# A change to a kernel

A Trainium2 kernel in raw Bass. Each change is traced through the code before it is run; then its result is given, and at the end why.

## The inputs

The reference program's inputs, by name, type and shape:

~~~text
L0_attn_x: float32 [16, 512, 128]
L0_attn_W_in: float32 [128, 512]
L0_attn_W_xp: float32 [256, 129]
L0_attn_W_B: float32 [64, 256]
L0_attn_W_C: float32 [64, 256]
L0_attn_W_out: float32 [256, 128]
L0_attn_D: float32 [256]
L0_attn_A_log: float32 []
L0_ffn_Wg: float32 [8, 128]
L0_ffn_ln_scale: float32 [8, 128]
L0_ffn_ln_bias: float32 [8, 128]
L0_ffn_W1: float32 [8, 128, 32]
L0_ffn_b1: float32 [8, 32]
L0_ffn_W2: float32 [8, 32, 128]
L0_ffn_b2: float32 [8, 128]
L1_attn_Wq: float32 [1024, 128]
L1_attn_Wk: float32 [1024, 128]
L1_attn_Wv: float32 [128, 128]
L1_attn_Wdl: float32 [192, 128]
L1_attn_Wdt: float32 [16, 128]
L1_attn_Wout: float32 [128, 128]
L1_attn_A_log: float32 [16]
L1_attn_dt_bias: float32 [16]
L1_attn_Lp: float32 [16, 12]
L1_attn_ln_g: float32 [128]
L1_attn_ln_b: float32 [128]
L1_ffn_wf: float32 [128, 128]
L1_ffn_uf: float32 [128, 128]
L1_ffn_bf: float32 [128]
L1_ffn_wi: float32 [128, 128]
L1_ffn_ui: float32 [128, 128]
L1_ffn_bi: float32 [128]
L1_ffn_wc: float32 [128, 128]
L1_ffn_uc: float32 [128, 128]
L1_ffn_bc: float32 [128]
L1_ffn_wo: float32 [128, 128]
L1_ffn_uo: float32 [128, 128]
L1_ffn_bo: float32 [128]
L1_ffn_in_c: float32 [128]
~~~

## The kernel

This version passes the check below. Parts that the changes do not touch are left out, as marked.

~~~python
import numpy as np
B, T, D = 16, 512, 128
TILES = T // 128
INNER, STATE = 256, 64
E, HID = 8, 32
H, HS, HD = 16, 64, 8
LEVELS = 10
CHUNK = 32
NODES = 32
EPS = 1e-5
BIG = 1e30
def _weight_columns():
# ... lines 13 to 27 left out
    at, out = 0, {}
# ... lines 29 to 32 left out
def build(nc, x, weights, consts, out):
# ... lines 34 to 37 left out
    ACT, ALU, AX = mybir.ActivationFunctionType, mybir.AluOpType, mybir.AxisListType
    wat, wwidth = _offsets(_weight_columns())
    cat, cwidth = _offsets(_const_columns())
    with ExitStack() as ctx:
        def sb(name, cols, dt=fp32, rows=128):
# ... lines 43 to 47 left out
        kept = wat["WinT"][0]
        W = sb("W", kept)
        K = sb("K", cwidth)
        def w(name, a=0, b=None, rows=128):
            at, width = wat[name]
            t = W if at < kept else gx
            at -= 0 if at < kept else kept
            return t[0:rows, at + a:at + (width if b is None else b)]
        def k(name, a=0, b=None, rows=128):
            at, width = cat[name]
            return K[0:rows, at + a:at + (width if b is None else b)]
        def tile(t, n, width=128):
            return t[:, n * width:(n + 1) * width]
        ident = k("ident")
        MB = sb("MB", INNER)
        MC = sb("MC", INNER)
        Mdelta = sb("Mdelta", 128)
        Gh = sb("Gh", H * 128, fp32r)
        Gl = sb("Gl", H * 128, fp32r)
        GT = sb("GT", H * 128)
        gates_xh = sb("gates_xh", 3 * D, fp32r)
        gates_xl = sb("gates_xl", 3 * D, fp32r)
        bias_u = sb("bias_u", 2)
        neg_a0 = sb("neg_a0", 1)
        neg_a1 = sb("neg_a1", H)
        expert_b = sb("expert_b", E * HID, bf16, 32)
        b2_b = sb("b2_b", D, bf16, 32)
        ones = sb("ones", 1)
# ... lines 76 to 86 left out
        xi = sb("xi", 2 * T)
        y = sb("y", 2 * T)
        th = sb("th", 2 * T)
        gelu = sb("gelu", 2 * T)
        lgT = sb("lgT", T, fp32, 32)
        oh = sb("oh", T, fp32, 32)
        ohT = lgT
        lv = sb("lv", 4 * 128 + 64)
        am = lv[0:32, :]
# ... lines 96 to 99 left out
        mv1 = sb("mv1", TILES * 2)
        sm1 = sb("sm1", 2 * TILES)
# ... lines 102 to 117 left out
        gx = sb("gx", H * T)
        pair = sb("pair", TILES * 512)
# ... lines 120 to 123 left out
        rbit = sb("rbit", 5)
# ... lines 125 to 127 left out
        vbd = sb("vbd", TILES * 512)
# ... lines 129 to 140 left out
        WQ, WK = w("Wq"), w("Wk")
# ... lines 142 to 144 left out
        end_hx = free[0:7] + [tile(GT, n, T) for n in range(4)] + [tile(gx, n, T) for n in range(5)]
        end_res = free[7:14] + [tile(vp, n, T) for n in range(4)] + [tile(gx, n, T) for n in range(5, 9)] + [res[:, :]]
# ... lines 147 to 154 stand in the diff
            c0_ps c1_ps ch0_ready ch1_ready yd0_ready yd1_ready z0_ps z1_ps th0_ready th1_ready
            sz0_ready sz1_ready y0_ready y1_ready u0_ps u1_ps g0_ready g1_ready out0_ps x1_ready
            st1_ready mv1_ready ln1_ready r1_ready xn1_ready x1T_ps x1T_ready x1Th_ready x1Tl_ready vdw_ps vdw_ready hx_stored
# ... lines 158 to 164 left out
        R = {n: sem(n) for n in names}
        def later(i, n=0):
            return not (isinstance(i, int) and i == 0 and n == 0)
        def view(ap, spec, **sizes):
            return ap.rearrange(spec, **sizes)
        def spread(ap, shape):
            return ap.broadcast_to(shape)
# ... lines 172 to 180 stand in the diff
            stages(B - 1, None)
# ... lines 182 to 194 stand in the diff
                src = x[j:j + 1] if isinstance(j, int) else x[bass.ds(j, 1)]
                sp.dma_start(view(xin[:, :], "p (a k d) -> p a k d", a=1, d=D),
# ... lines 197 to 199 left out
            def store_hx(i):
                sp.wait_ge(R["vdw_ready"], 4 * i + 4)
                sp.dma_start(view(row(hx_dram, i), "p (k d) -> p k d", d=D),
                             view(vdw[:, :], "p (k c) -> p k c", k=TILES)[:, :, 304:432]).then_inc(R["hx_stored"], 16)
            def store_res(i):
                sp.wait_ge(R["res_ready"], i + 1)
                sp.dma_start(row(res_dram, i), res[:, :]).then_inc(R["res_stored"], 16)
            def load(group):
                for b in range(*GROUPS[group]):
                    sp.dma_start(end_hx[b], row(hx_dram, b)).then_inc(R[f"end_loaded{group}"], 16)
# ... lines 210 to 216 stand in the diff
                    sp.wait_ge(R["hx_stored"], 16 * (B - 1))
# ... lines 218 to 227 stand in the diff
                        sp.wait_ge(R["end_add"], b + 1)
                        sp.dma_start(view(out[b], "(k p) d -> p k d", p=128),
                                     view(end_hx[b], "p (k d) -> p k d", d=D)).then_inc(R["end_stored"], 16)
                sp.wait_ge(R["res_stored"], 16 * (B - 1))
                sp.wait_ge(R["hx_stored"], 16 * B)
                sp.wait_ge(R["m_ps"], 4 * B)
                sp.wait_ge(R["r_ps"], 4 * B)
                load(1)
                sp.wait_ge(R["s_ps"], 4 * B)
                load(2)
                store(0)
# ... lines 239 to 284 stand in the diff
                    pe.wait_ge(R["g0_ready"], 1)
                pe.wait_ge(R["xn_ready"], j + 1)
# ... lines 287 to 292 stand in the diff
                    pe.wait_ge(R["g1_ready"], 1)
                pe.wait_ge(R["xh_ready"], j + 1)
                for n in range(TILES):
                    mm = pe.transpose(tile(P0[1], n), tile(xh, n), ident)
                mm.then_inc(R["xhT_ps"], 1)
            def logits(j):
                if not isinstance(j, int):
                    pe.wait_ge(R["tg_ready"], j - 1)
                elif j == 1:
# ... lines 302 to 307 stand in the diff
                pe.matmul(P0[bank][:, :], lhs, xnT[:, :], start=True, stop=True).then_inc(R[done], 1)
            def scan_x(j):
                project(j, 1, "xhT_ready", j + 1, w("Win", 0, 128), "xi0_ps")
                project(j, 2, "top1_steps", 7 * j + 1, w("Win", 128, 256), "xi1_ps")
            def scan_b(j):
                project(j, 0, "delta_ready", j + 1, MB[:, 0:128], "b0_ps")
                project(j, 1, "xi0_ready", j + 1, MB[:, 128:256], "b1_ps")
            def scan_c(j, q):
                if q == 0:
                    project(j, 2, "xi1_ready", j + 1, MC[:, 0:128], "c0_ps")
                else:
                    project(j, 0, "bx0_ready", j + 1, MC[:, 128:256], "c1_ps")
            def gate_z(j, q):
                if q == 0:
                    project(j, 1, "bx1_ready", j + 1, w("Win", 256, 384), "z0_ps")
                else:
                    project(j, 2, "ch0_ready", j + 1, w("Win", 384, 512), "z1_ps")
            def gate_u(j, q):
# ... lines 326 to 346 left out
            def turn_x1(j):
# ... lines 348 to 352 left out
                for n in range(TILES):
                    mm = pe.transpose(tile(P1[0], n), tile(xn1, n), ident)
                mm.then_inc(R["x1T_ps"], 1)
            def values(j):
# ... lines 357 to 364 left out
                    pe.matmul(P1[(2 + n) % 5][:, 0:VDW], tile(x1T, n), w("Wvdw"), start=True, stop=True)\
                        .then_inc(R["vdw_ps"], 1)
            def heads(i, a, b):
                for h in range(a, b):
                    if h < 4:
                        pe.wait_ge(R["vdw_ready"], 4 * i + h + 1)
                    else:
# ... lines 372 to 379 stand in the diff
            def running_sums(i):
# ... lines 381 to 383 left out
                for n in range(1, TILES):
                    mm = pe.matmul(P1[2][:, H * n:64], spread(ones[:, 0:1], [128, 128]), g[:, 0:64 - H * n],
                                   start=False, stop=(n == TILES - 1))
                mm.then_inc(R["cgT_ps"], 1)
# ... lines 388 to 481 left out
            def project_out(i):
                pe.wait_ge(R["ytT_ready"], i + 1)
                for n in range(TILES):
                    mm = pe.matmul(tile(P1[1], n), tile(ytT, n), w("WoutT"), start=True, stop=True)
                mm.then_inc(R["wo_ps"], 1)
            def recurrence(i, j, n):
# ... lines 488 to 492 left out
                pe.wait_ge(R[free], B if j is None else j + 1)
# ... lines 494 to 498 left out
            def stages(i, j):
                if j is None:
                    for n in range(3):
                        recurrence(i, j, n)
# ... lines 503 to 509 stand in the diff
                    running_sums(i)
# ... lines 511 to 521 stand in the diff
                    cell_out()
                if i is not None:
                    heads(i, 12, 14)
                if j is not None:
# ... lines 526 to 533 stand in the diff
                    pair_scores(i, 0)
# ... lines 535 to 587 left out
            def cell_out():
                pe.wait_ge(R["c_ready"], B)
                pe.wait_ge(R["tf_ready"], B)
# ... lines 591 to 632 stand in the diff
                    .then_inc(R["ln0_steps"], 1)
                act.wait_ge(R["ln0_steps"], 2 * j + 1)
                act.activation(sm0[:, 4:8], sm0[:, 0:4], ACT.Exp, scale=-0.5).then_inc(R["r0_ready"], 1)
                act.wait_ge(R["vr_steps"], 2 * j + 2)
# ... lines 637 to 647 stand in the diff
                act.activation(xhT[:, :], P0[1][:, :], ACT.Copy).then_inc(R["xhT_ready"], 1)
            def delta(j):
# ... lines 650 to 652 left out
                act.activation(sp0[:, :], P0[0][:, :], ACT.Abs).then_inc(R["sp0_steps"], 1)
                act.wait_ge(R["sp0_steps"], 3 * j + 1)
                act.activation(sp0[:, :], sp0[:, :], ACT.Exp, scale=-1.0).then_inc(R["sp0_steps"], 1)
                act.wait_ge(R["sp0_steps"], 3 * j + 2)
                act.activation(sp0[:, :], sp0[:, :], ACT.Ln, bias=1.0).then_inc(R["sp0_steps"], 1)
            def decay(j):
                act.wait_ge(R["delta_ready"], j + 1)
                act.activation(decay0[:, :], decay0[:, :], ACT.Exp, scale=neg_a0[:, 0:1]).then_inc(R["decay0_ready"], 1)
            def xi_copy(j):
                if later(j):
                    act.wait_ge(R["yd1_ready"], j)
# ... lines 664 to 681 stand in the diff
                    .then_inc(R[ln], 1)
                act.wait_ge(R[ln], i + 1)
                act.activation(sm[:, 4:8], sm[:, 0:4], ACT.Exp, scale=-0.5).then_inc(R[done], 1)
            def rstd2(i):
                rstd(i, mv2[:, :], sm2, "mv2_ready", "ln2_ready", "r2_ready")
            def turned1(i):
                if later(i):
                    act.wait_ge(R["lev_ps"], 4 * i)
                act.wait_ge(R["x1T_ps"], i + 1)
                act.activation(x1T[:, :], P1[0][:, :], ACT.Copy).then_inc(R["x1T_ready"], 1)
            def high_part(i):
                if later(i):
                    act.wait_ge(R["g_ps"], i)
                act.wait_ge(R["x1T_ps"], i + 1)
                act.activation(x1Th[:, :], P1[0][:, :], ACT.Copy).then_inc(R["x1Th_ready"], 1)
            def values(i):
# ... lines 698 to 778 left out
            def recurrence(i, n):
                ps, done = (("f_ps", "tf_ready"), ("i_ps", "ti_ready"), ("g_ps", "tg_ready"))[n]
                act.wait_ge(R[ps], i + 1)
                act.activation((tf, ti, tg)[n][:, :], P0[n][:, :], ACT.Tanh, bias=w("gate_b", n, n + 1),
                               scale=(0.5, 0.5, 1.0)[n]).then_inc(R[done], 1)
            def end_tanh(b):
                act.wait_ge(R["end_sum"], b + 1)
                act.activation(end_hx[b], end_hx[b], ACT.Tanh).then_inc(R["end_tanh"], 1)
            def stages(i, j):
# ... lines 788 to 791 left out
                if i is not None:
                    if j is None:
                        gate_logs(i)
                    heads(i, 0, 2)
                    if j is not None:
# ... lines 797 to 803 stand in the diff
                if j is None:
                    gelus()
# ... lines 806 to 810 left out
                if j is not None:
                    delta(j)
                if i is not None:
# ... lines 814 to 821 stand in the diff
                    heads(i, 12, 14)
                    if later(i):
# ... lines 824 to 831 stand in the diff
                    left_halves(i, 0, 2)
# ... lines 833 to 835 left out
# ... lines 836 to 842 stand in the diff
                        end_tanh(b)
                if j is not None:
                    rstd(j, mv1[:, :], sm1, "mv1_ready", "ln1_ready", "r1_ready")
# ... lines 846 to 856 left out
            def after():
                for b in range(*GROUPS[2]):
# ... lines 859 to 918 stand in the diff
                                           rbit[:, level - 1:level], ALU.mult))
                step(dve.scalar_tensor_tensor(own_coef[:, 0:5], ones_to[:, 1:6], -2.0, ones_to[:, 0:5], ALU.mult, ALU.add))
                step(dve.tensor_copy(own_coef[:, 5:6], ones_to[:, 5:6]))
# ... lines 922 to 938 stand in the diff
                last.then_inc(R[mv_ready], 1)
            def normalise(dst, src, mv, r):
                for n in range(TILES):
                    last = dve.tensor_scalar(tile(dst, n), tile(src, n), mv[:, 2 * n:2 * n + 1], r[:, n:n + 1],
                                             ALU.subtract, ALU.mult)
                return last
            def norm0(j):
# ... lines 946 to 955 left out
            def second_norm0(j):
                dve.wait_ge(R["q0_ready"], j + 1)
                dve.tensor_tensor(sm0[:, 24:28], sm0[:, 20:24], sm0[:, 4:8], ALU.mult).then_inc(R["rr_ready"], 1)
                if later(j):
                    dve.wait_ge(R["xhT_ps"], j)
                dve.wait_ge(R["rr_ready"], j + 1)
                normalise(xh, xin, mv0, sm0[:, 24:28]).then_inc(R["xh_ready"], 1)
            def turn_logits(j):
                dve.wait_ge(R["logit_ps"], j + 1)
                dve.transpose(lgT[:, :], P0[2][0:32, :]).then_inc(R["top1_steps"], 1)
# ... lines 966 to 992 left out
            def delta(j):
                dve.wait_ge(R["sp0_steps"], 3 * j + 3)
                if later(j):
                    dve.wait_ge(R["h1_ready"], j)
                dve.scalar_tensor_tensor(decay0[:, :], P0[0][:, :], 0.0, sp0[:, :], ALU.max, ALU.add)\
                    .then_inc(R["delta_ready"], 1)
            def scan_inputs(j):
                if later(j):
                    dve.wait_ge(R["out0_ps"], j)
                for q, bank in ((0, 0), (1, 1)):
                    dve.wait_ge(R[f"b{q}_ps"], j + 1)
                    dve.wait_ge(R[f"xi{q}_ready"], j + 1)
                    dve.tensor_tensor(tile(y, q, T), P0[bank][:, :], tile(xi, q, T), ALU.mult)\
                        .then_inc(R[f"bx{q}_ready"], 1)
# ... lines 1007 to 1028 left out
            def sum0(j):
                dve.wait_ge(R["out0_ps"], j + 1)
                if later(j):
                    dve.wait_ge(R["res_init"], j)
                dve.tensor_tensor(x1[:, :], P0[2][:, :], xin[:, :], ALU.add).then_inc(R["x1_ready"], 1)
            def norm1(i):
                dve.wait_ge(R["x1_ready"], i + 1)
                stats(x1, st1, mv1, "st1_ready", "mv1_ready", i)
                dve.wait_ge(R["r1_ready"], i + 1)
                if later(i):
                    dve.wait_ge(R["skip_ready"], i)
                    dve.wait_ge(R["r_ps"], 4 * i)
                normalise(xn1, x1, mv1, sm1[:, 4:8]).then_inc(R["xn1_ready"], 1)
            def low_part(i):
                dve.wait_ge(R["x1Th_ready"], i + 1)
                dve.tensor_tensor(x1Tl[:, :], x1T[:, :], x1Th[:, :], ALU.subtract).then_inc(R["x1Tl_ready"], 1)
# ... lines 1045 to 1201 left out
            def recurrence(i):
# ... lines 1203 to 1211 left out
                dve.scalar_tensor_tensor(cell[:, :], tf[:, :], 0.5, ti[:, :], ALU.mult, ALU.add).then_inc(R["c_ready"], 1)
            def cell_out():
                dve.wait_ge(R["cp_ps"], 1)
                dve.tensor_tensor(view(c_out[:, :], "p (k d) -> p k d", d=D), view(P0[0][:, :], "p (k d) -> p k d", d=D),
                                  spread(w("bo").unsqueeze(1), [128, TILES, D]), ALU.add).then_inc(R["cp_ready"], 1)
            def end_add(b):
                dve.wait_ge(R["end_tanh"], b + 1)
                if b == B - 1:
# ... lines 1220 to 1230 stand in the diff
                    if later(i):
# ... lines 1232 to 1276 left out
                if i is not None:
                    own_heads(i, 2)
                    level_sum(i, 2)
# ... lines 1280 to 1288 stand in the diff
                if i is not None:
# ... lines 1290 to 1295 left out
            def after():
                for b in range(GROUPS[2][0]):
                    end_add(b)
                attention_out(B - 1)
                stats2(B - 1)
                for b in range(GROUPS[2][0], B - 1):
# ... lines 1302 to 1308 stand in the diff
                pool.wait_ge(R["x1_ready"], j + 1)
                if later(j):
                    pool.wait_ge(R["res_stored"], 16 * j)
# ... lines 1312 to 1318 stand in the diff
                    pool.tensor_tensor(pw, pw, spread(cgt[:, H * n:H * n + H].unsqueeze(2), [128, H, CHUNK]), ALU.subtract)\
                        .then_inc(R["diff_ready"], 1)
            def level_values(i):
# ... lines 1322 to 1324 left out
                at = 0
                for n, runs in enumerate((((0, 5),), ((0, 3), (4, 1)), ((0, 4),), ((0, 3),))):
                    v = view(vdw[:, VDW * n:VDW * n + 128], "p (h e) -> p h e", e=HD)
                    bt = view(beta[:, 80 * n:80 * n + 80], "p (s h) -> p s h", h=H)
                    for slot, count in runs:
                        last = pool.tensor_tensor(view(vp[:, at:at + 128 * count], "p (s h e) -> p s h e", s=count, e=HD),
                                                  spread(v.unsqueeze(1), [128, count, H, HD]),
                                                  spread(bt[:, slot:slot + count].unsqueeze(3), [128, count, H, HD]),
                                                  ALU.mult)
# ... lines 1334 to 1340 stand in the diff
            def finish(i):
                pool.wait_ge(R["n_ready"], i + 1)
                pool.tensor_tensor(view(skip[:, :], "p (k d) -> p k d", d=D), view(skip[:, :], "p (k d) -> p k d", d=D),
                                   spread(w("lng").unsqueeze(1), [128, TILES, D]), ALU.mult).then_inc(R["ng_ready"], 1)
                pool.wait_ge(R["ng_ready"], i + 1)
                pool.tensor_tensor(res[:, :], res[:, :], skip[:, :], ALU.add).then_inc(R["res_ready"], 1)
# ... lines 1347 to 1354 stand in the diff
                    finish(i - 1)
                residual(i)
                keep_skip(i)
                if j is None:
                    pool.wait_ge(R["cp_ready"], 1)
                    for group, (a, b) in enumerate(GROUPS):
# ... lines 1361 to 1367 stand in the diff
def _pack(columns, parts):
    at, width = _offsets(columns)
# ... lines 1370 to 1373 left out
def _consts():
# ... lines 1375 to 1379 left out
    right = np.zeros((128, NODES), np.float32)
    at = 0
    for level in range(5, 0, -1):
        size = 1 << level
        for m in range(CHUNK // size):
            inside = (q // size == m)
            first = q % size < size // 2
# ... lines 1387 to 1401 left out
    expert = np.zeros((8, E * HID), np.float32)
# ... lines 1403 to 1423 left out
    rows = lambda v, n=128: _np.repeat(v.reshape(1, -1), n, 0)
    heads = lambda v: _np.concatenate([_columns_of(v[:H * HS // 2], HS), _columns_of(v[H * HS // 2:], HS)], 0)
# ... lines 1426 to 1458 left out
~~~

## The check

Each version is built for the chip and then run in the instruction-level simulator with its race detector on. The run must end, and the outputs must be finite and agree with the reference within bounds. A version can fail by a data race, a semaphore race, a deadlock, NaN or inf, wrong values, a read of memory that it has not written, or a refusal by the build. The simulator fills memory that was never written with NaN and refuses most reads of bytes that still belong to an earlier tile.

## Change 1, to the kernel above

~~~diff
--- before.py
+++ after.py
@@ -147,8 +147,7 @@
         c_out = sp0
         P0 = [psum(f"p0_{n}") for n in range(3)]
         P1 = [psum(f"p1_{n}") for n in range(5)]
-        names = """loaded heads_loaded folded basis setup_ps setup_ev setup_done G_ps G_ready Gh_ready Gl_ready
-            gates_xh_ready gates_xl_ready
+        names = """ident_loaded front_loaded products_loaded consts_loaded heads_loaded loaded folded setup_ps setup_ev bias_ready G_ps G_ready Gh_ready Gl_ready gates_xh_ready gates_xl_ready
             x_loaded st0_ready mv0_ready ln0_steps r0_ready vr_steps q0_ready rr_ready xn_ready xh_ready
             xnT_ps xhT_ps xnT_ready xhT_ready logit_ps top1_steps ohT_ready delta_ps sp0_steps delta_ready decay0_ready
             xi0_ps xi1_ps xi0_ready xi1_ready b0_ps b1_ps bx0_ready bx1_ready h0_ready h1_ready
@@ -172,9 +171,8 @@
         def head_bank(h):
             return P1[(2 + h) % 5] if h < 4 else P1[(3, 4, 0)[(h - 4) % 3]]
         block = ctx.enter_context(nc.Block())
-        def schedule(eng, stages, before, after):
-            before()
-            stages(None, 0)
+        def schedule(eng, first, stages, after):
+            first()
             stages(0, 1)
             with eng.Fori(1, B - 1) as i:
                 stages(i, i + 1)
@@ -182,13 +180,15 @@
             after()
         @block.sync
         def _(sp):
-            def before():
+            def first():
                 load_x(0)
-                first = wat["Wq"][0]
-                sp.dma_start(gx[:, 0:first - kept], weights[:, kept:first]).then_inc(R["loaded"], 16)
-                sp.dma_start(K[:, :], consts).then_inc(R["loaded"], 16)
-                sp.dma_start(W[:, :], weights[:, 0:kept]).then_inc(R["loaded"], 16)
-                sp.dma_start(gx[:, first - kept:wwidth - kept], weights[:, first:wwidth]).then_inc(R["heads_loaded"], 16)
+                heads, rest, front = wat["Wq"][0], cat["sel6"][0], wat["Wvdw"][0]
+                sp.dma_start(K[:, 0:rest], consts[:, 0:rest]).then_inc(R["ident_loaded"], 16)
+                sp.dma_start(W[:, 0:front], weights[:, 0:front]).then_inc(R["front_loaded"], 16)
+                sp.dma_start(gx[:, 0:heads - kept], weights[:, kept:heads]).then_inc(R["products_loaded"], 16)
+                sp.dma_start(K[:, rest:cwidth], consts[:, rest:cwidth]).then_inc(R["consts_loaded"], 16)
+                sp.dma_start(gx[:, heads - kept:wwidth - kept], weights[:, heads:wwidth]).then_inc(R["heads_loaded"], 16)
+                sp.dma_start(W[:, front:kept], weights[:, front:kept]).then_inc(R["loaded"], 16)
             def load_x(j):
                 if later(j):
                     sp.wait_ge(R["x1_ready"], j)
@@ -210,7 +210,7 @@
                     if b < B - 1:
                         sp.dma_start(end_res[b], row(res_dram, b)).then_inc(R[f"end_loaded{group}"], 16)
             def stages(i, j):
-                if i is not None and j is not None:
+                if j is not None:
                     load_x(j)
                 if j is None:
                     sp.wait_ge(R["res_stored"], 16 * (B - 2))
@@ -218,10 +218,9 @@
                     sp.wait_ge(R["x1_ready"], B)
                     sp.wait_ge(R["u1_ps"], B)
                     load(0)
-                if i is not None:
-                    if later(i):
-                        store_res(i - 1)
-                    store_hx(i)
+                if later(i):
+                    store_res(i - 1)
+                store_hx(i)
             def after():
                 def store(group):
                     for b in range(*GROUPS[group]):
@@ -239,46 +238,84 @@
                 store(1)
                 store(2)
                 sp.wait_ge(R["end_stored"], 16 * B)
-            schedule(sp, stages, before, after)
+            schedule(sp, first, stages, after)
         @block.tensor
         def _(pe):
-            def before():
-                pe.wait_ge(R["loaded"], 48)
-                for n, half in enumerate(("B", "C")):
-                    rows = slice(64 * n, 64 * n + 64)
-                    for q in range(2):
-                        mm = pe.matmul(P0[n][:, 256 * q:256 * q + 256],
-                                       w("WxpT", 128 * q, 128 * q + 128)[rows, :], w("WBC")[rows, :],
-                                       start=True, stop=True)
+            def delta_weights():
+                pe.wait_ge(R["front_loaded"], 16)
+                pe.wait_ge(R["products_loaded"], 16)
+                for q in range(2):
+                    mm = pe.matmul(P1[1][:, 0:128], w("WinT", 128 * q, 128 * q + 128),
+                                   spread(w("wdelta", q, q + 1), [128, 128]), start=(q == 0), stop=(q == 1))
                 mm.then_inc(R["setup_ps"], 1)
+            def expert_bias():
                 for e in range(E):
                     mm = pe.matmul(P1[0][32 * (e % 4):32 * (e % 4) + 32, e // 4:e // 4 + 1],
                                    w("W1", HID * e, HID * e + HID), w("lnb", e, e + 1), start=True, stop=True)
                 mm.then_inc(R["setup_ps"], 1)
-                for q in range(2):
-                    mm = pe.matmul(P1[1][:, 0:128], w("WinT", 128 * q, 128 * q + 128),
-                                   spread(w("wdelta", q, q + 1), [128, 128]), start=(q == 0), stop=(q == 1))
+            def inner_products():
+                for n in range(2):
+                    rows = slice(64 * n, 64 * n + 64)
+                    for q in range(2):
+                        mm = pe.matmul(P1[3 + n][:, 256 * q:256 * q + 256],
+                                       w("WxpT", 128 * q, 128 * q + 128)[rows, :], w("WBC")[rows, :],
+                                       start=True, stop=True)
                 mm.then_inc(R["setup_ps"], 1)
-                pe.wait_ge(R["setup_ev"], 2)
+            def scan_weights():
+                pe.wait_ge(R["setup_ev"], 4)
                 for n in range(2):
                     for q in range(2):
                         mm = pe.matmul(P1[2][:, 256 * n:256 * n + 256], w("WinT", 128 * q, 128 * q + 128),
-                                       tile(xi, n, 512)[:, 256 * q:256 * q + 256], start=(q == 0), stop=(q == 1))
-                mm.then_inc(R["setup_ps"], 1)
-                pe.wait_ge(R["setup_done"], 3)
-            def fold_heads(a, b):
-                pe.wait_ge(R["heads_loaded"], 16)
-                for m in range(a, b):
-                    g, lhs, rhs = m // 2, (WQ, WK)[m % 2], (WK, WQ)[m % 2]
-                    if m >= 5:
-                        pe.wait_ge(R["G_ready"], m - 4)
-                    for a in range(4):
-                        h = 4 * g + a
-                        rows, cols = slice(HS * (h // 8), HS * (h // 8) + HS), slice(D * (h % 8), D * (h % 8) + D)
-                        mm = pe.matmul(P1[m % 5][:, 128 * a:128 * a + 128], lhs[rows, cols], rhs[rows, cols],
-                                       start=True, stop=True)
-                    mm.then_inc(R["G_ps"], 1)
-            def turn_x(j):
+                                       tile(y, n, 512)[:, 256 * q:256 * q + 256], start=(q == 0), stop=(q == 1))
+                    mm.then_inc(R["setup_ps"], 1)
+            def fold_heads(order, m):
+                bank = (0, 1, 3, 4)[order % 4]
+                if order < 4:
+                    pe.wait_ge(R["heads_loaded"], 16)
+                    if order == 0:
+                        pe.wait_ge(R["bias_ready"], 1)
+                    else:
+                        pe.wait_ge(R["setup_ev"], 3 if order == 1 else 4)
+                else:
+                    pe.wait_ge(R["G_ready"], order - 3)
+                g, lhs, rhs = m // 2, (WQ, WK)[m % 2], (WK, WQ)[m % 2]
+                for a in range(4):
+                    h = 4 * g + a
+                    rows, cols = slice(HS * (h // 8), HS * (h // 8) + HS), slice(D * (h % 8), D * (h % 8) + D)
+                    mm = pe.matmul(P1[bank][:, 128 * a:128 * a + 128], lhs[rows, cols], rhs[rows, cols],
+                                   start=True, stop=True)
+                mm.then_inc(R["G_ps"], 1)
+            def first():
+                pe.wait_ge(R["ident_loaded"], 16)
+                turn_xn(0)
+                delta_weights()
+                logits(0)
+                turn_xh(0)
+                pe.wait_ge(R["setup_ev"], 3)
+                deltas(0)
+                expert_bias()
+                inner_products()
+                scan_x(0)
+                fold_heads(0, 0)
+                scan_weights()
+                pe.wait_ge(R["setup_ev"], 5)
+                scan_b(0)
+                pe.wait_ge(R["setup_ev"], 6)
+                scan_c(0, 0)
+                fold_heads(1, 2)
+                scan_c(0, 1)
+                gate_z(0, 0)
+                fold_heads(2, 4)
+                gate_z(0, 1)
+                fold_heads(3, 6)
+                gate_u(0, 0)
+                gate_u(0, 1)
+                out0(0)
+                for g in range(4):
+                    fold_heads(4 + g, 2 * g + 1)
+                turn_x1(0)
+                values(0)
+            def turn_xn(j):
                 if not isinstance(j, int):
                     pe.wait_ge(R["tf_ready"], j - 1)
                 elif j == 1:
@@ -287,6 +324,7 @@
                 for n in range(TILES):
                     mm = pe.transpose(tile(P0[0], n), tile(xn, n), ident)
                 mm.then_inc(R["xnT_ps"], 1)
+            def turn_xh(j):
                 if not isinstance(j, int):
                     pe.wait_ge(R["ti_ready"], j - 1)
                 elif j == 1:
@@ -302,6 +340,7 @@
                     pe.wait_ge(R["x1_ready"], 1)
                 pe.wait_ge(R["xnT_ready"], j + 1)
                 pe.matmul(P0[2][0:32, :], w("WgT"), xnT[:, :], start=True, stop=True).then_inc(R["logit_ps"], 1)
+            def deltas(j):
                 pe.matmul(P0[0][:, :], Mdelta[:, :], xnT[:, :], start=True, stop=True).then_inc(R["delta_ps"], 1)
             def project(j, bank, free, value, lhs, done):
                 pe.wait_ge(R[free], value)
@@ -372,8 +411,8 @@
                         pe.wait_ge(R["gx_copied"], 16 * i + h - 2)
                     if h == 0:
                         pe.wait_ge(R["x1Tl_ready"], i + 1)
-                        if not later(i):
-                            pe.wait_ge(R["Gl_ready"], 1)
+                    if not later(i) and h % 8 == 0:
+                        pe.wait_ge(R["Gl_ready"], h // 8 + 1)
                     pe.matmul(head_bank(h)[:, :], tile(Gl, h), x1Th[:, :], start=True, stop=False)
                     pe.matmul(head_bank(h)[:, :], tile(Gh, h), x1Tl[:, :], start=False, stop=False)
                     pe.matmul(head_bank(h)[:, :], tile(Gh, h), x1Th[:, :], start=False, stop=True).then_inc(R["gx_ps"], 1)
@@ -503,7 +542,8 @@
                 if i is not None:
                     heads(i, 0, 4)
                 if j is not None:
-                    turn_x(j)
+                    turn_xn(j)
+                    turn_xh(j)
                 if i is not None:
                     heads(i, 4, 6)
                     heads(i, 6, 7)
@@ -511,11 +551,10 @@
                     heads(i, 7, 8)
                 if j is not None:
                     logits(j)
+                    deltas(j)
                 if i is not None:
                     left_ends(i)
                     heads(i, 8, 12)
-                else:
-                    fold_heads(0, 5)
                 if j is not None:
                     scan_x(j)
                 else:
@@ -526,8 +565,6 @@
                     scan_b(j)
                 if i is not None:
                     heads(i, 14, H)
-                else:
-                    fold_heads(5, 8)
                 if j is not None:
                     scan_c(j, 0)
                 if i is not None:
@@ -591,42 +628,68 @@
                 for n in range(TILES):
                     mm = pe.matmul(tile(P0[0], n), tile(cell, n), w("uo"), start=True, stop=True)
                 mm.then_inc(R["cp_ps"], 1)
-            schedule(pe, stages, before, lambda: None)
+            schedule(pe, first, stages, lambda: None)
         @block.scalar
         def _(act):
             def logs():
                 act.preload_act_table_set("natural_log_exp_and_others")
             def gelus():
                 act.preload_act_table_set("gelu_and_others")
-            def before():
+            def scan_weights():
+                for n, dst in enumerate((MB, MC)):
+                    act.wait_ge(R["setup_ps"], 4 + n)
+                    act.activation(dst[:, :], P1[2][:, 256 * n:256 * n + 256], ACT.Copy).then_inc(R["setup_ev"], 1)
+            def fold_heads(order, m):
+                act.wait_ge(R["G_ps"], order + 1)
+                act.activation(tile((pair, GT)[m % 2], m // 2, 512), P1[(0, 1, 3, 4)[order % 4]][:, :], ACT.Copy,
+                               scale=HS ** -0.5).then_inc(R["G_ready"], 1)
+            def heads_high_part():
+                act.wait_ge(R["G_ready"], 4)
+                for half in range(2):
+                    act.activation(tile(Gh, half, 1024), tile(pair, half, 1024), ACT.Copy).then_inc(R["Gh_ready"], 1)
+            def first():
                 logs()
                 rstd0(0)
-                act.wait_ge(R["loaded"], 48)
+                act.wait_ge(R["front_loaded"], 16)
                 act.activation(neg_a0[:, :], w("A0"), ACT.Exp).then_inc(R["setup_ev"], 1)
-                act.activation(neg_a1[:, :], w("A1"), ACT.Exp).then_inc(R["setup_done"], 1)
+                act.wait_ge(R["setup_ev"], 1)
+                act.mul(neg_a0[:, :], neg_a0[:, :], -1.0).then_inc(R["setup_ev"], 1)
+                turned_n(0)
                 act.wait_ge(R["setup_ps"], 1)
+                act.activation(Mdelta[:, :], P1[1][:, 0:128], ACT.Copy).then_inc(R["setup_ev"], 1)
+                turned_h(0)
+                delta(0)
+                act.wait_ge(R["setup_ps"], 3)
                 for n in range(2):
-                    cp = act.activation(tile(xi, n, 512), P0[n][:, :], ACT.Copy)
+                    cp = act.activation(tile(y, n, 512), P1[3 + n][:, :], ACT.Copy)
                 cp.then_inc(R["setup_ev"], 1)
-                act.wait_ge(R["setup_ps"], 3)
-                act.activation(Mdelta[:, :], P1[1][:, 0:128], ACT.Copy).then_inc(R["setup_ev"], 1)
-                act.wait_ge(R["setup_ps"], 4)
-                act.activation(MB[:, :], P1[2][:, 0:256], ACT.Copy).then_inc(R["setup_ev"], 1)
-                act.activation(MC[:, :], P1[2][:, 256:512], ACT.Copy).then_inc(R["setup_ev"], 1)
-                act.mul(w("uo"), w("uo"), 0.5).then_inc(R["setup_ev"], 1)
-                act.wait_ge(R["setup_ev"], 6)
-                act.mul(neg_a0[:, :], neg_a0[:, :], -1.0).then_inc(R["setup_done"], 1)
-            def fold_heads(a, b):
-                if a == 0:
-                    act.wait_ge(R["heads_loaded"], 16)
-                    act.activation(gates_xh[:, :], w("gates_x"), ACT.Copy).then_inc(R["gates_xh_ready"], 1)
-                for m in range(a, b):
-                    act.wait_ge(R["G_ps"], m + 1)
-                    act.activation(tile((pair, GT)[m % 2], m // 2, 512), P1[m % 5][:, :], ACT.Copy, scale=HS ** -0.5)\
-                        .then_inc(R["G_ready"], 1)
-                if b == 8:
-                    act.wait_ge(R["G_ready"], 8)
-                    act.activation(Gh[:, :], pair[:, :], ACT.Copy).then_inc(R["Gh_ready"], 1)
+                xi_copy(0)
+                act.wait_ge(R["setup_ev"], 2)
+                decay(0)
+                fold_heads(0, 0)
+                scan_weights()
+                gelus()
+                fold_heads(1, 2)
+                gate_tanh(0, 0)
+                fold_heads(2, 4)
+                gate_tanh(0, 1)
+                fold_heads(3, 6)
+                gate_gelu(0, 0)
+                gate_gelu(0, 1)
+                logs()
+                act.wait_ge(R["heads_loaded"], 16)
+                act.activation(gates_xh[:, :], w("gates_x"), ACT.Copy).then_inc(R["gates_xh_ready"], 1)
+                heads_high_part()
+                act.wait_ge(R["loaded"], 16)
+                act.activation(neg_a1[:, :], w("A1"), ACT.Exp).then_inc(R["setup_ev"], 1)
+                act.mul(w("uo"), w("uo"), 0.5)
+                fold_heads(4, 1)
+                fold_heads(5, 3)
+                rstd(0, mv1[:, :], sm1, "mv1_ready", "ln1_ready", "r1_ready")
+                fold_heads(6, 5)
+                fold_heads(7, 7)
+                turned1(0)
+                high_part(0)
             def rstd0(j):
                 act.wait_ge(R["mv0_ready"], j + 1)
                 act.activation(sm0[:, 0:4], view(mv0[:, :], "p (k s) -> p k s", s=2)[:, :, 1], ACT.Ln, bias=EPS)\
@@ -637,11 +700,12 @@
                 act.activation(sm0[:, 16:20], sm0[:, 12:16], ACT.Ln, bias=EPS).then_inc(R["ln0_steps"], 1)
                 act.wait_ge(R["ln0_steps"], 2 * j + 2)
                 act.activation(sm0[:, 20:24], sm0[:, 16:20], ACT.Exp, scale=-0.5).then_inc(R["q0_ready"], 1)
-            def turned(j):
+            def turned_n(j):
                 if later(j):
                     act.wait_ge(R["z1_ps"], j)
                 act.wait_ge(R["xnT_ps"], j + 1)
                 act.activation(xnT[:, :], P0[0][:, :], ACT.Copy).then_inc(R["xnT_ready"], 1)
+            def turned_h(j):
                 if later(j):
                     act.wait_ge(R["u1_ps"], j)
                 act.wait_ge(R["xhT_ps"], j + 1)
@@ -664,18 +728,17 @@
                 for q, bank in ((0, 1), (1, 2)):
                     act.wait_ge(R[f"xi{q}_ps"], j + 1)
                     act.activation(tile(xi, q, T), P0[bank][:, :], ACT.Copy).then_inc(R[f"xi{q}_ready"], 1)
-            def gates0(j):
-                for q, bank in ((0, 1), (1, 2)):
-                    if later(j):
-                        act.wait_ge(R[f"y{q}_ready"], j)
-                    act.wait_ge(R[f"z{q}_ps"], j + 1)
-                    act.activation(tile(th, q, T), P0[bank][:, :], ACT.Tanh, scale=0.5).then_inc(R[f"th{q}_ready"], 1)
+            def gate_tanh(j, q):
                 if later(j):
+                    act.wait_ge(R[f"y{q}_ready"], j)
+                act.wait_ge(R[f"z{q}_ps"], j + 1)
+                act.activation(tile(th, q, T), P0[1 + q][:, :], ACT.Tanh, scale=0.5).then_inc(R[f"th{q}_ready"], 1)
+            def gate_gelu(j, q):
+                if q == 0 and later(j):
                     act.wait_ge(R["out0_ps"], j)
-                for q in range(2):
-                    act.wait_ge(R[f"u{q}_ps"], j + 1)
-                    act.activation(tile(gelu, q, T), P0[q][:, :], ACT.Gelu, bias=bias_u[:, q:q + 1])\
-                        .then_inc(R[f"g{q}_ready"], 1)
+                act.wait_ge(R[f"u{q}_ps"], j + 1)
+                act.activation(tile(gelu, q, T), P0[q][:, :], ACT.Gelu, bias=bias_u[:, q:q + 1])\
+                    .then_inc(R[f"g{q}_ready"], 1)
             def rstd(i, mv, sm, ready, ln, done):
                 act.wait_ge(R[ready], i + 1)
                 act.activation(sm[:, 0:4], view(mv, "p (k s) -> p k s", s=2)[:, :, 1], ACT.Ln, bias=EPS)\
@@ -797,7 +860,8 @@
                         gate_logs(i)
                     heads(i, 2, 4)
                 if j is not None:
-                    turned(j)
+                    turned_n(j)
+                    turned_h(j)
                 if i is not None:
                     heads(i, 4, 6)
                     lam_logs(i)
@@ -814,8 +878,6 @@
                     heads(i, 8, 10)
                     level_decay(i)
                     heads(i, 10, 12)
-                else:
-                    fold_heads(0, 5)
                 if j is not None:
                     xi_copy(j)
                 if i is not None:
@@ -824,8 +886,6 @@
                         rstd2(i - 1)
                 if j is not None:
                     decay(j)
-                if i is None:
-                    fold_heads(5, 8)
                 if i is not None:
                     heads(i, 14, H)
                     pair_distance(i)
@@ -836,7 +896,10 @@
                     node_matrices(i)
                 gelus()
                 if j is not None:
-                    gates0(j)
+                    gate_tanh(j, 0)
+                    gate_tanh(j, 1)
+                    gate_gelu(j, 0)
+                    gate_gelu(j, 1)
                     logs()
                 else:
                     for b in range(GROUPS[2][0]):
@@ -859,60 +922,51 @@
                     end_tanh(b)
                 logs()
                 rstd2(B - 1)
-            schedule(act, stages, before, after)
+            schedule(act, first, stages, after)
         @block.vector
         def _(dve):
-            def before():
-                norm0(0)
-                second_norm0(0)
-                dve.wait_ge(R["loaded"], 48)
+            steps = [0]
+            def step(ins):
+                steps[0] += 1
+                ins.then_inc(R["folded"], 1)
+                dve.wait_ge(R["folded"], steps[0])
+            def expert_weights():
+                step(dve.tensor_copy(expert_b[:, :], k("expert", rows=32)))
+                dve.wait_ge(R["setup_ps"], 2)
+                dve.tensor_tensor(bias_u[:, :], P1[0][:, 0:2], w("b1"), ALU.add).then_inc(R["bias_ready"], 1)
+                w1 = view(w("W1"), "p (e h) -> p e h", e=E)
+                step(dve.tensor_tensor(w1, w1, spread(w("lns").unsqueeze(2), [128, E, HID]), ALU.mult))
+                step(dve.tensor_scalar(w("Wout0"), w("Wout0"), 0.5, None, ALU.mult))
+            def expert_sums():
                 b2 = w("b2", rows=32)
-                steps = [0]
-                def step(ins):
-                    steps[0] += 1
-                    ins.then_inc(R["folded"], 1)
-                    dve.wait_ge(R["folded"], steps[0])
-                part, rest = am[:, 0:128], am[:, 128:256]
-                step(dve.memset(am[:, 256:384], 0.0))
+                part, rest = th[0:32, 0:128], th[0:32, 128:256]
+                step(dve.memset(th[0:32, 256:384], 0.0))
                 for n in range(3):
                     step(dve.tensor_copy(b2_b[:, :], b2 if n == 0 else rest))
                     step(dve.tensor_copy(part, b2_b[:, :]))
-                    step(dve.tensor_tensor(rest, b2 if n == 0 else rest, part, ALU.subtract))
-                    step(dve.scalar_tensor_tensor(am[:, 256:384], part, k("b2_part", n, n + 1, 32), am[:, 256:384],
+                    if n < 2:
+                        step(dve.tensor_tensor(rest, b2 if n == 0 else rest, part, ALU.subtract))
+                    step(dve.scalar_tensor_tensor(th[0:32, 256:384], part, k("b2_part", n, n + 1, 32), th[0:32, 256:384],
                                                   ALU.mult, ALU.add))
-                step(dve.tensor_copy(b2_b[:, :], am[:, 256:384]))
-                step(dve.tensor_copy(expert_b[:, :], k("expert", rows=32)))
-                step(dve.memset(oh[:, :], 0.0))
-                step(dve.memset(ones[:, :], 1.0))
+                step(dve.tensor_copy(b2_b[:, :], th[0:32, 256:384]))
+            def later_weights():
                 step(dve.tensor_tensor_scan(upto[:, :], spread(ones[:, 0:1], [128, 128]), ident, 0.0, ALU.mult, ALU.add))
-                dve.wait_ge(R["setup_ps"], 2)
-                step(dve.tensor_tensor(bias_u[:, :], P1[0][:, 0:2], w("b1"), ALU.add))
-                w1 = view(w("W1"), "p (e h) -> p e h", e=E)
-                step(dve.tensor_tensor(w1, w1, spread(w("lns").unsqueeze(2), [128, E, HID]), ALU.mult))
+                dve.wait_ge(R["loaded"], 16)
                 dl = w("Wvdw", 128, 288)
                 step(dve.tensor_tensor(dl, dl, w("Lp"), ALU.mult))
-                step(dve.tensor_scalar(w("Wout0"), w("Wout0"), 0.5, None, ALU.mult))
                 step(dve.tensor_scalar(w("gates_c"), w("gates_c"), 0.5, None, ALU.mult))
                 step(dve.tensor_scalar(w("gate_b", 0, 2), w("gate_b", 0, 2), 0.5, None, ALU.mult))
                 step(dve.tensor_scalar(cell[:, :], spread(w("c0"), [128, T]), 2.0, None, ALU.mult))
-                dve.wait_ge(R["setup_done"], 1)
-                step(dve.tensor_scalar(neg_a1[:, :], neg_a1[:, :], -1.0, None, ALU.mult))
-                dve.sem_inc(R["setup_done"], 1)
-                dve.wait_ge(R["setup_done"], 3)
             def node_vectors():
-                steps = [0]
-                def step(ins):
-                    steps[0] += 1
-                    ins.then_inc(R["basis"], 1)
-                    dve.wait_ge(R["basis"], steps[0])
                 step(dve.transpose(left_t[:, :], k("left")))
                 step(dve.tensor_reduce(member[:, :], view(left_t[:, :], "p (c n) -> p n c", c=4), AX.X, ALU.add))
                 step(dve.tensor_tensor(member[:, :], member[:, :], k("right"), ALU.add))
                 at = 0
                 for level in range(5, 0, -1):
                     count = CHUNK >> level
-                    step(dve.tensor_reduce(rbit[:, level - 1:level], k("right", at, at + count), AX.X, ALU.add))
+                    last = dve.tensor_reduce(rbit[:, level - 1:level], k("right", at, at + count), AX.X, ALU.add)
                     at += count
+                step(last)
                 step(dve.memset(ones_to[:, 0:1], 1.0))
                 for level in range(1, 6):
                     step(dve.tensor_tensor(ones_to[:, level:level + 1], ones_to[:, level - 1:level],
@@ -922,17 +976,44 @@
                 left = view(k("left"), "p (c s) -> p c s", c=4)
                 step(dve.scalar_tensor_tensor(left, spread(k("own_chunk").unsqueeze(2), [128, 4, CHUNK]), k("diag", 31, 32),
                                               left, ALU.mult, ALU.add))
-            def heads_low_part():
+            def gates_low_part():
+                dve.wait_ge(R["setup_ev"], 7)
+                step(dve.tensor_scalar(neg_a1[:, :], neg_a1[:, :], -1.0, None, ALU.mult))
                 dve.wait_ge(R["gates_xh_ready"], 1)
                 dve.tensor_tensor(gates_xl[:, :], w("gates_x"), gates_xh[:, :], ALU.subtract).then_inc(R["gates_xl_ready"], 1)
-                dve.wait_ge(R["Gh_ready"], 1)
-                dve.tensor_tensor(Gl[:, :], pair[:, :], Gh[:, :], ALU.subtract).then_inc(R["Gl_ready"], 1)
+            def heads_low_part(half):
+                dve.wait_ge(R["Gh_ready"], half + 1)
+                dve.tensor_tensor(tile(Gl, half, 1024), tile(pair, half, 1024), tile(Gh, half, 1024), ALU.subtract)\
+                    .then_inc(R["Gl_ready"], 1)
+            def first():
+                norm0(0)
+                second_norm0(0)
+                step(dve.memset(ones[:, :], 1.0))
+                step(dve.memset(oh[:, :], 0.0))
+                dve.wait_ge(R["consts_loaded"], 16)
+                turn_logits(0)
+                top1(0)
+                delta(0)
+                expert_weights()
+                expert_sums()
+                scan_inputs(0)
+                scans(0)
+                gate0(0, 0)
+                gate0(0, 1)
+                later_weights()
+                node_vectors()
+                gates_low_part()
+                sum0(0)
+                norm1(0)
+                heads_low_part(0)
+                low_part(0)
+                heads_low_part(1)
             def stats(src, st, mv, st_ready, mv_ready, i):
                 for n in range(TILES):
                     last = dve.bn_stats(st[:, 6 * n:6 * n + 6], tile(src, n))
                 last.then_inc(R[st_ready], 1)
                 if not isinstance(i, int):
-                    dve.wait_ge(R["loaded"], 48)
+                    dve.wait_ge(R["loaded"], 16)
                 dve.wait_ge(R[st_ready], i + 1)
                 for n in range(TILES):
                     last = dve.bn_aggr(mv[:, 2 * n:2 * n + 2], st[:, 6 * n:6 * n + 6])
@@ -1220,11 +1301,11 @@
                     dve.wait_ge(R["res_ready"], B)
                 dve.tensor_tensor(end_hx[b], end_hx[b], end_res[b], ALU.add).then_inc(R["end_add"], 1)
             def stages(i, j):
-                if i is not None and j is not None:
+                if j is not None:
                     norm0(j)
                 if i is not None:
                     gate_inputs(i)
-                if i is not None and j is not None:
+                if j is not None:
                     second_norm0(j)
                 if i is not None:
                     gates1(i)
@@ -1280,9 +1361,6 @@
                     pair_weights(i, 3)
                     tile_sum(i, 2)
                     level_sum(i, 3)
-                if i is None:
-                    heads_low_part()
-                    node_vectors()
                 if j is not None:
                     sum0(j)
                     norm1(j)
@@ -1302,7 +1380,7 @@
                     end_add(b)
                 norm2(B - 1)
                 end_add(B - 1)
-            schedule(dve, stages, before, after)
+            schedule(dve, first, stages, after)
         @block.gpsimd
         def _(pool):
             def residual(j):
@@ -1312,7 +1390,7 @@
                 pool.tensor_tensor(view(res[:, :], "p (k d) -> p k d", d=D), view(x1[:, :], "p (k d) -> p k d", d=D),
                                    spread(w("lnbias").unsqueeze(1), [128, TILES, D]), ALU.add).then_inc(R["res_init"], 1)
             def pair_differences(i):
-                pool.wait_ge(R["loaded"], 48)
+                pool.wait_ge(R["loaded"], 16)
                 pool.wait_ge(R["cgrow_ready"], i + 1)
                 for n in range(TILES):
                     pw = view(tile(pair, n, 512), "p (m t) -> p m t", t=CHUNK)
@@ -1334,7 +1412,7 @@
                         at += 128 * count
                 last.then_inc(R["vp_ready"], 1)
             def keep_skip(i):
-                pool.wait_ge(R["loaded"], 48)
+                pool.wait_ge(R["loaded"], 16)
                 if later(i):
                     pool.wait_ge(R["ob_ready"], i)
                 pool.tensor_copy(skip[:, :], xn1[:, :]).then_inc(R["skip_ready"], 1)
@@ -1347,8 +1425,6 @@
             def end_sum(b):
                 pool.tensor_tensor(end_hx[b], end_hx[b], c_out[:, :], ALU.add).then_inc(R["end_sum"], 1)
             def stages(i, j):
-                if i is None:
-                    return
                 pair_differences(i)
                 level_values(i)
                 if later(i):
@@ -1361,7 +1437,8 @@
                         pool.wait_ge(R[f"end_loaded{group}"], 16 * (2 * (b - a) - (b == B)))
                         for n in range(a, b):
                             end_sum(n)
-            schedule(pool, stages, lambda: pool.memset(vbd[:, :], 0.0).then_inc(R["vbd_zero"], 1), lambda: finish(B - 1))
+            schedule(pool, lambda: pool.memset(vbd[:, :], 0.0).then_inc(R["vbd_zero"], 1),
+                     stages, lambda: finish(B - 1))
 def _columns_of(a, rows=128):
     n = a.shape[0] // rows
     return a.reshape(n, rows, -1).transpose(1, 0, 2).reshape(rows, -1)
~~~

### Trace

1. The diff, hunk by hunk.
 - Names: `basis`, `setup_done` are removed; `ident_loaded`, `front_loaded`, `products_loaded`, `consts_loaded`, `bias_ready` are added.
 - `schedule`: `first()` replaces `before()` plus `stages(None, 0)`.
 - SP: weights and constants come in six DMAs, split at `sel6`, `Wvdw` and `Wq`; `stages` loses its None tests.
 - PE: `delta_weights` (P1[1]), `expert_bias` (P1[0]), `inner_products` (P1[3], P1[4]), `scan_weights` (P1[2], from `y`) and `fold_heads(order, m)` on banks 0, 1, 3, 4; `turn_x` and `logits` are split; `heads` waits for `Gl_ready` at h = 0 and 8.
 - ACT: set-up is interleaved, `Gh` is written in halves, and `turned` and `gates0` are split.
 - DVE: set-up is reordered, scratch moves from `am` to `th`, and `Gl` is written in halves.
 - Pool and `stats`: `loaded` is compared with 16.

2. `setup_ps` is incremented by PE only: delta_weights 1, expert_bias 2, inner_products 3, scan_weights 4 and 5. `setup_ev` is incremented by ACT only: neg_a0 Exp 1, mul 2, Mdelta 3, the `y` copies 4, MB 5, MC 6, neg_a1 Exp 7. DVE waits for 7 before negating `neg_a1`, and PE waits for 3, 4, 5, 6. Every number matches its producer.

3. Do the opening instructions wait in a circle? PE `turn_xn(0)` needs `xn_ready` from DVE `norm0(0)`, which needs ACT `rstd0(0)`, and these come first on both engines. `logits(0)` needs `xnT_ready`, which ACT gives before it waits for `setup_ps` 1. `deltas(0)` needs `setup_ev` 3, given before `turned_h(0)`. DVE `delta(0)` needs three `sp0_steps`, which ACT gives right after. No cycle stands here.

4. Are the split loads ordered for DVE? It waits for `consts_loaded` but never for `ident_loaded`. `turn_logits(0)` waits for `logit_ps`, and PE posts that after `pe.wait_ge(R["ident_loaded"], 16)`, so `ident` is ordered. `W1`, `lns`, `b1`, `Wout0` follow `setup_ps` 2, which PE posts after front and products. Which side of `Wvdw` holds `b2` and `A0` is in the left-out column list and cannot be decided here. `Lp`, `gates_c`, `gate_b` and `c0` follow `loaded`.

5. Does `W1` change under a reader? `expert_bias` reads the raw values, and DVE scales them after `setup_ps` 2. The scaled ones are wanted in `gate_u(0, q)`, which PE issues after `scan_c(0, 1)` waited for `bx0_ready`, a DVE increment behind `expert_weights` and `expert_sums`. VectorE is a strict FIFO, so that increment covers them.

6. Scratch in `y` and `th`. ACT fills `y` at `setup_ev` 4 and PE reads it in `scan_weights`. DVE overwrites `y` in `scan_inputs(0)` after `b0_ps`, which follows those matmuls in PE's program order. `th[0:32, ...]` is DVE's until `scan_inputs`; ACT writes `th` after `z0_ps`, whose matmul waited for `bx1_ready`. In `expert_sums` the skipped subtraction at n = 2 would only have fed an unread `rest`.

7. Head folds by bank. Order 0 on P1[0] waits for `bias_ready`; order 1 on P1[1] for ev 3; orders 2 and 3 on P1[3], P1[4] for ev 4, posted after both copies. Orders 4 to 7 wait for `G_ready` 1 to 4, matching their banks' earlier readers. `turn_x1(0)` reuses P1[0], read by ACT's order 4: `xn1_ready` comes from DVE after `r1_ready`, which ACT posts behind orders 4 and 5. `values(0)` reuses banks 3 and 4, and its operand `x1T` is written by ACT behind order 7, though its wait lines are left out.

8. `Gh` and `Gl` halves: 1024 columns are 8 heads. `heads` waits for `h // 8 + 1`, so 1 at h = 0 and 2 at h = 8. `pair` columns for all eight are written by orders 0 to 3, and `heads_high_part` waits for `G_ready` 4.

9. `scan_weights`, which uses one bank for both halves. PE:
 `mm = pe.matmul(P1[2][:, 256 * n:256 * n + 256], ...)`, then inside the n loop `mm.then_inc(R["setup_ps"], 1)`.
 At n = 0 two matmuls fill columns 0:256, and `setup_ps` becomes 4. PE goes straight on to n = 1 with no wait and writes columns 256:512.
 ACT: `act.wait_ge(R["setup_ps"], 4 + n)`, then at n = 0 it reads `P1[2][:, 0:256]` into MB.
 Is anything between ACT's first read and PE's n = 1 writes? PE's next wait is `setup_ev` 5, after the loop. ACT is released at 4, not at 5. So the two are unordered.

10. Do disjoint columns save it? Columns 0:512 of fp32 are 2 KiB, exactly one bank, and both accesses cover all four quadrants. The Trainium skill's PSUM page says that a TensorE write against a ScalarE read of one bank and quadrant raises PSUM_COLLISION even at disjoint columns, and that ordering must go by bank × quadrant, not by address. The replaced code posted one increment after both halves and ACT waited for it before either copy, so the exposure is new.

11. Does timing hide it? ACT reaches the wait after `decay(0)` and `fold_heads(0, 0)`. The latter needs `G_ps` 1, posted just before PE's `scan_weights`, and copies 512 columns. ACT may therefore arrive somewhat after `setup_ps` 4, while PE runs two 256-column fp32 matmuls. No line forces PE to have finished, and an order check by semaphores does not rely on time. The start of n = 1 clears has_written bits but not data, so MB would stay right in values; the fault is the conflict itself.

12. Remaining places. `act.mul(w("uo"), ...)` has no increment, but later ACT increments cover it before `cell_out`. The `rbit` reductions are covered by `step(last)`. Table sets: `decay(0)` precedes `gelus()`, and the `neg_a1` Exp follows `logs()`. Pool has only `vbd` zeroing before `stages(0, 1)`. SP's `load_x(1)` still waits for `x1_ready` 1.

13. Weighing. Semaphore counts, scratch reuse and fold banks close. The one open place is P1[2]: PE writes its second half while ACT may read the first, ordered by nothing. The forecast is a data race of the PSUM bank kind, during set-up. The doubt is whether the detector compares whole banks or only bytes, plus the unseen column order for `b2` and `A0`.

Verdict before the run: it fails with a data race (chance of passing: 32 in 100).

### Result

The version failed with a data race.

~~~text
PsumBankConflict: PSUM bank conflict (core 0): Activation READ(p1_2) and the earlier PE WRITE(p1_2) both use PSUM bank 5, partitions 0-31, and nothing orders them: the earlier instruction is PE instruction #34 and engine Activation is only synchronized with PE instructions through #32.
Prior Instruction I-220 :  PE Matmult out=[dt.float32@p1_2_set+256:[[512, 128], [1, 256]]] in=[dt.float32@y_set+768:[[1024, 128], [1, 256]], dt.float32@gx_set+128:[[8192, 128], [1, 128]]] start_tensor_calc=False stop_tensor_calc=True tile_size=(128, 128) tile_position=(0, 0)  update:S[setup_ps]++1
Current Instruction I-1303 : ACT Activation wait:S[setup_ps]>=4 out=[dt.float32@MB_set:[[256, 128], [1, 256]]] in=[dt.float32@p1_2_set:[[512, 128], [1, 256]], 0, 1, 0] func=ActivationFunctionType.Copy  update:S[setup_ev]++1
~~~

## Trying a fix

Steps 9 and 10 found this fault. I-220, PE #34 at `p1_2_set+256`, is the n = 1 product; I-1303 copies `MB` at `setup_ps` 4, synchronized only through #32. Separate banks for the halves supply the order and keep the early `MB` copy; waiting for 5 would give it up.

~~~diff
--- before.py
+++ after.py
@@ -266,5 +266,5 @@
                 for n in range(2):
                     for q in range(2):
-                        mm = pe.matmul(P1[2][:, 256 * n:256 * n + 256], w("WinT", 128 * q, 128 * q + 128),
+                        mm = pe.matmul(P1[2 + n][:, 256 * n:256 * n + 256], w("WinT", 128 * q, 128 * q + 128),
                                        tile(y, n, 512)[:, 256 * q:256 * q + 256], start=(q == 0), stop=(q == 1))
                     mm.then_inc(R["setup_ps"], 1)
@@ -639,5 +639,5 @@
                 for n, dst in enumerate((MB, MC)):
                     act.wait_ge(R["setup_ps"], 4 + n)
-                    act.activation(dst[:, :], P1[2][:, 256 * n:256 * n + 256], ACT.Copy).then_inc(R["setup_ev"], 1)
+                    act.activation(dst[:, :], P1[2 + n][:, 256 * n:256 * n + 256], ACT.Copy).then_inc(R["setup_ev"], 1)
             def fold_heads(order, m):
                 act.wait_ge(R["G_ps"], order + 1)
~~~

The `MC` half moves to `P1[3]`. PE has waited for `setup_ev` 4 by then, so ACT has copied the inner products out of that bank. PE waits for `setup_ev` 6 before `scan_c(0, 0)`, ahead of fold order 2 on `P1[3]`, so the bank is free again. No count or allocation changes. The remaining risk is a later fault hidden by this one, mainly the split loads and left-out lines; a pass is more likely than not. Chance of passing: 77 in 100.

The patched version passed the check.

The run confirms that the race is gone and that no second fault shows in the check; the patched version was not run on a chip. The patch cures the fault and gives up no part of the change. "supply the order" is false: separate banks add no order between I-220 and I-1303, they remove the need for one. The wait in `fold_heads` for order 2 still names `setup_ev` 4; the wait for 6 in `first` protects `P1[3]`.

## Why change 1 failed

The deciding rule, that two engines may not be in one PSUM bank and quadrant at once whatever the columns, comes from the Trainium skill's PSUM page and from the message. By that page a chip is harmed where the two overlap: an error status and mostly wrong data for the reader. Before the change, a single increment after both halves, awaited ahead of either copy, protected these lines. Chip run: not run.

The trace in hindsight. The forecast was right, and steps 9 and 10 decided it.

Step 11 is false in "MB would stay right in values": on the chip, colliding reads mostly return wrong data, by the PSUM page; cleared bits are beside the point.

Step 1 overstates in "`stages` loses its None tests": in SP's `stages` the tests of `i` go, and those of `j` stay. Step 8 undercounts in "for all eight": orders 0 to 3 fill all 2048 columns of `pair`, which are sixteen heads, eight to each half. Neither touches the verdict.

Steps 5 and 7 rested partly on left-out lines (`gate_u`, the waits of `values`), and step 4 left the side of `b2` and `A0` open. The failing run settles the doubt of step 13: the checker reports the conflict by bank and partitions, not by bytes. The patched version passed with the loads unchanged, which settles the column order of step 4 for the simulator check.

To carry over. When one completion increment is split into one per part and the consumer is released after the first, check that the parts not yet written lie in another PSUM bank or another quadrant, or that their writes are ordered after the consumer's read: different columns of the same bank and quadrant still conflict between any two of PE, ACT and DVE.
